# Attention stage: per-unit output moves, replicated query-stack loads, moved DVE evacuation and inversion points, start-up waits and the tile-step container

A Trainium2 kernel in raw Bass, reviewed for correctness before it was run.

## The reference

~~~python
import numpy as np
import jax
import jax.numpy as jnp
def _softmax(x, axis=-1):
    return jax.nn.softmax(x, axis=axis)
def _gelu(x):
    return jax.nn.gelu(x, approximate=True)
def _silu(x):
    return jax.nn.silu(x)
def _sigmoid(x):
    return jax.nn.sigmoid(x)
def _layernorm(x, axis=-1, eps=1e-05):
    m = jnp.mean(x, axis=axis, keepdims=True)
    v = jnp.var(x, axis=axis, keepdims=True)
    return (x - m) / jnp.sqrt(v + eps)
def _scatter_add(tgt, idx, src, axis=0):
    return tgt.at[idx].add(src)
def _segment_sum(src, seg, n):
    return jax.ops.segment_sum(src, seg, n)
kernel_name = 'mk_seq_postln_d1_jaxref_r4_94fb8f'
def setup_inputs(seed: int=0):
    np.random.seed(seed)
    _w = jnp.asarray
    def _L0_attn_setup():
        import math
        import jax, jax.numpy as jnp
        import numpy as np
        N_EMBD = 256
        N_HEAD = 16
        NUM_BUCKETS = 32
        MAX_DISTANCE = 128
        def _relative_position_bucket(relative_position, num_buckets=NUM_BUCKETS, max_distance=MAX_DISTANCE):
            rp = -jnp.minimum(relative_position, 0)
            max_exact = num_buckets // 2
            is_small = rp < max_exact
            rp_large = max_exact + (jnp.log(rp.astype(jnp.float32) / max_exact + 1e-10) / math.log(max_distance / max_exact) * (num_buckets - max_exact)).astype(jnp.int32)
            rp_large = jnp.minimum(rp_large, num_buckets - 1)
            return jnp.where(is_small, rp, rp_large)
        key = jax.random.key(seed)
        ks = jax.random.split(key, 6)
        B, T, C = (4, 512, N_EMBD)
        s_in = 1.0 / math.sqrt(C)
        x = jax.random.normal(ks[0], (B, T, C), dtype=jnp.float32)
        W_attn = jax.random.normal(ks[1], (3 * C, C), dtype=jnp.float32) * s_in
        b_attn = jnp.zeros((3 * C,), dtype=jnp.float32)
        W_proj = jax.random.normal(ks[2], (C, C), dtype=jnp.float32) * s_in
        b_proj = jnp.zeros((C,), dtype=jnp.float32)
        rel_emb = jax.random.normal(ks[3], (NUM_BUCKETS, N_HEAD), dtype=jnp.float32) * 0.02
        return {'x': x, 'W_attn': W_attn, 'b_attn': b_attn, 'W_proj': W_proj, 'b_proj': b_proj, 'rel_emb': rel_emb}
    _L0_attn_in = _L0_attn_setup()
    def _L0_ffn_setup():
        import jax, jax.numpy as jnp
        import numpy as np
        D_MODEL = 256
        HIDDEN = 1024
        N_ROUTING = 2
        key = jax.random.key(seed)
        ks = jax.random.split(key, 10)
        s = 0.02
        x = jax.random.normal(ks[0], (4, 1024, D_MODEL), dtype=jnp.float32)
        gate_w = jax.random.normal(ks[1], (N_ROUTING, D_MODEL), dtype=jnp.float32) * s
        w1 = jax.random.normal(ks[2], (N_ROUTING, D_MODEL, HIDDEN), dtype=jnp.float32) * s
        b1 = jax.random.normal(ks[3], (N_ROUTING, HIDDEN), dtype=jnp.float32) * s
        w2 = jax.random.normal(ks[4], (N_ROUTING, HIDDEN, D_MODEL), dtype=jnp.float32) * s
        b2 = jax.random.normal(ks[5], (N_ROUTING, D_MODEL), dtype=jnp.float32) * s
        sw1 = jax.random.normal(ks[6], (D_MODEL, HIDDEN), dtype=jnp.float32) * s
        sb1 = jax.random.normal(ks[7], (HIDDEN,), dtype=jnp.float32) * s
        sw2 = jax.random.normal(ks[8], (HIDDEN, D_MODEL), dtype=jnp.float32) * s
        sb2 = jax.random.normal(ks[9], (D_MODEL,), dtype=jnp.float32) * s
        return {'x': x, 'gate_w': gate_w, 'w1': w1, 'b1': b1, 'w2': w2, 'b2': b2, 'sw1': sw1, 'sb1': sb1, 'sw2': sw2, 'sb2': sb2}
    _L0_ffn_in = _L0_ffn_setup()
    _d = {'L0_attn_x': _L0_attn_in['x'], 'L0_attn_W_attn': _L0_attn_in['W_attn'], 'L0_attn_b_attn': _L0_attn_in['b_attn'], 'L0_attn_W_proj': _L0_attn_in['W_proj'], 'L0_attn_b_proj': _L0_attn_in['b_proj'], 'L0_attn_rel_emb': _L0_attn_in['rel_emb'], 'L0_ffn_gate_w': _L0_ffn_in['gate_w'], 'L0_ffn_w1': _L0_ffn_in['w1'], 'L0_ffn_b1': _L0_ffn_in['b1'], 'L0_ffn_w2': _L0_ffn_in['w2'], 'L0_ffn_b2': _L0_ffn_in['b2'], 'L0_ffn_sw1': _L0_ffn_in['sw1'], 'L0_ffn_sb1': _L0_ffn_in['sb1'], 'L0_ffn_sw2': _L0_ffn_in['sw2'], 'L0_ffn_sb2': _L0_ffn_in['sb2']}
    _x0 = _d['L0_attn_x']
    _d['L0_attn_x'] = jax.random.normal(jax.random.fold_in(jax.random.key(seed), 1), (4, 1024, 256), dtype=_x0.dtype)
    del _x0
    return _d
def reference(L0_attn_x, L0_attn_W_attn, L0_attn_b_attn, L0_attn_W_proj, L0_attn_b_proj, L0_attn_rel_emb, L0_ffn_gate_w, L0_ffn_w1, L0_ffn_b1, L0_ffn_w2, L0_ffn_b2, L0_ffn_sw1, L0_ffn_sb1, L0_ffn_sw2, L0_ffn_sb2):
    def _L0_attn_ref(x, W_attn, b_attn, W_proj, b_proj, rel_emb):
        import math
        import jax, jax.numpy as jnp
        import numpy as np
        N_EMBD = 256
        N_HEAD = 16
        NUM_BUCKETS = 32
        MAX_DISTANCE = 128
        def _relative_position_bucket(relative_position, num_buckets=NUM_BUCKETS, max_distance=MAX_DISTANCE):
            rp = -jnp.minimum(relative_position, 0)
            max_exact = num_buckets // 2
            is_small = rp < max_exact
            rp_large = max_exact + (jnp.log(rp.astype(jnp.float32) / max_exact + 1e-10) / math.log(max_distance / max_exact) * (num_buckets - max_exact)).astype(jnp.int32)
            rp_large = jnp.minimum(rp_large, num_buckets - 1)
            return jnp.where(is_small, rp, rp_large)
        B, T, C = x.shape
        H = N_HEAD
        D = C // H
        qkv = x @ W_attn.T + b_attn
        q, k, v = jnp.split(qkv, 3, axis=-1)
        q = q.reshape(B, T, H, D).transpose(0, 2, 1, 3)
        k = k.reshape(B, T, H, D).transpose(0, 2, 1, 3)
        v = v.reshape(B, T, H, D).transpose(0, 2, 1, 3)
        pos = jnp.arange(T)
        rel_pos = pos[None, :] - pos[:, None]
        buckets = _relative_position_bucket(rel_pos)
        rel_bias = rel_emb[buckets]
        rel_bias = rel_bias.transpose(2, 0, 1)[None]
        att = jnp.einsum('bhqd,bhkd->bhqk', q, k) * (1.0 / math.sqrt(D))
        att = att + rel_bias
        causal = jnp.tril(jnp.ones((T, T), dtype=bool))
        att = jnp.where(causal[None, None], att, -jnp.inf)
        att = jax.nn.softmax(att, axis=-1)
        y = jnp.einsum('bhqk,bhkd->bhqd', att, v)
        y = y.transpose(0, 2, 1, 3).reshape(B, T, C)
        y = y @ W_proj.T + b_proj
        return y
    def _L0_ffn_ref(x, gate_w, w1, b1, w2, b2, sw1, sb1, sw2, sb2):
        import jax, jax.numpy as jnp
        import numpy as np
        D_MODEL = 256
        HIDDEN = 1024
        N_ROUTING = 2
        B, S, D = x.shape
        xf = x.reshape(-1, D)
        gate_scores = xf @ gate_w.T
        gate_probs = jax.nn.softmax(gate_scores, axis=-1)
        top1 = jnp.argmax(gate_probs, axis=-1)
        one_hot = jax.nn.one_hot(top1, N_ROUTING, dtype=xf.dtype)
        masked = xf[None, :, :] * one_hot.T[:, :, None]
        h = jax.nn.relu(jnp.einsum('end,edh->enh', masked, w1) + b1[:, None, :])
        expert_out = jnp.einsum('enh,ehd->end', h, w2) + b2[:, None, :]
        routing_output = expert_out.sum(axis=0)
        shared = jax.nn.relu(xf @ sw1 + sb1) @ sw2 + sb2
        return (routing_output + shared).reshape(B, S, D)
    x = L0_attn_x
    x = _layernorm(x + _L0_attn_ref(x, L0_attn_W_attn, L0_attn_b_attn, L0_attn_W_proj, L0_attn_b_proj, L0_attn_rel_emb), axis=-1)
    x = _layernorm(x + _L0_ffn_ref(x, L0_ffn_gate_w, L0_ffn_w1, L0_ffn_b1, L0_ffn_w2, L0_ffn_b2, L0_ffn_sw1, L0_ffn_sb1, L0_ffn_sw2, L0_ffn_sb2), axis=-1)
    return x
_drawn_inputs = setup_inputs
def setup_inputs(seed=0):
    import zlib
    import numpy as np
    out = dict(_drawn_inputs(seed))
    spreads = {'L0_attn_b_attn': (0.0, 0.1), 'L0_attn_b_proj': (0.0, 0.1)}
    factors = {'L0_attn_rel_emb': 25.859, 'L0_ffn_b1': 5.17, 'L0_ffn_sb1': 6.774, 'L0_ffn_sb2': 2.81}
    for name, (base, spread) in spreads.items():
        noise = np.random.default_rng([zlib.crc32(name.encode()), seed]).standard_normal(out[name].shape)
        drawn = base * np.exp(spread * noise) if base else spread * noise
        out[name] = jnp.asarray(drawn.astype(out[name].dtype))
    for name, factor in factors.items():
        out[name] = (out[name] * factor).astype(out[name].dtype)
    return out
~~~

## The kernel before

This version passed the check below.

Parts that the change does not touch are left out, as marked.

~~~python
from contextlib import ExitStack
from types import SimpleNamespace
import numpy as np
import concourse.bass as bass
from concourse import mybir
F32 = mybir.dt.float32
F32R = mybir.dt.float32r
I32 = mybir.dt.int32
BF16 = mybir.dt.bfloat16
ALU = mybir.AluOpType
ACT = mybir.ActivationFunctionType
AX = mybir.AxisListType
P = 128
B, T, C = 4, 1024, 256
H, D = 16, 16
HID = 1024
E = 2
KC = C // P
TT = 512
NB = TT // P
TILES = B * T // TT
TPB = T // TT
HC = HID // P
UH = 4
UNITS = H // UH
KB = T // P
BUCKETS = 32
WIN = 2 * P
NPART = 3
STACK = 2 * NPART * D
GUARD = 3
KROWS = STACK + GUARD
EPS = 1e-5
MASKED = -1.0e30
EXP_TOP = 72.0
EXP_BOTTOM = 65.0
NORM_SLACK = 1.015
SELF_SLACK = 0.01
STEPS = []
# ... lines 40 to 52 left out
NSTEP = len(STEPS)
HALF_END = [sum(s[0] <= half for s in STEPS) for half in range(TPB)]
PAIRS = UH // 2
SLOTS = 3
PBUFS = 8
# ... lines 58 to 65 left out
NEAR_STEPS = [s for s in range(NSTEP) if near(STEPS[s])]
# ... lines 67 to 77 left out
def build(nc, x, w_attn, b_attn, w_proj, b_proj, rel_emb, gate_w, w1, b1, w2, b2, sw1, sb1, sw2, sb2,
          buckets, out):
    with ExitStack() as ctx:
        def sb(name, shape, dt=F32):
            return ctx.enter_context(nc.sbuf_tensor(name, shape, dt))
        def dram(name, shape, dt):
            return nc.dram_tensor(name, shape, dt, kind="Internal").ap()
# ... lines 85 to 93 left out
        slots = ctx.enter_context(nc.psum_tensor("slots", [P, SLOTS, 2, TT], F32))
        o_ps = ctx.enter_context(nc.psum_tensor("o_ps", [P, 2, TT], F32))
        TILE_BYTES = NB * C * 4
# ... lines 97 to 103 left out
        with ExitStack() as held:
            bias_t = held.enter_context(nc.sbuf_tensor("bias_t", [P, H, WIN], F32))
            wide = held.enter_context(nc.sbuf_tensor("wide", [1, 1], I32))
# ... lines 107 to 113 left out
def region(nc, ctx, name, size):
    at = -(-nc.sbuf_base // 32) * 32
    ctx.enter_context(nc.sbuf_tensor(name, [P, size // 4], F32))
# ... lines 117 to 119 left out
PRODUCTS = [(0, 0), (0, 1), (1, 0)]
# ... lines 121 to 125 left out
def project_in(nc, slots, o_ps, ident, wp_hi, wp_lo, bp_row, v_all, shared_at, bias_t, wide, qk_d, guard_d,
               x_tiles, w_attn, b_attn, w_proj, b_proj, rel_emb, buckets):
    HG = H // KC
    with ExitStack() as ctx:
        def sb(name, shape, dt=F32):
            return ctx.enter_context(nc.sbuf_tensor(name, shape, dt))
        def sem(name):
            return ctx.enter_context(nc.semaphore(name))
# ... lines 134 to 143 left out
        NC = 2 * KC
# ... lines 145 to 156 left out
        bias_rows = nc.dram_tensor("bias_rows", [P, H, 3 * P], F32, kind="Internal").ap()
# ... lines 158 to 179 left out
        with nc.Block() as block:
            @block.sync
            def _(sp):
                sp.dma_start(stage_w[:, 0:6, :], w_attn.rearrange("(n p) c -> p n c", p=P)).then_inc(ld_w, 16)
                sp.dma_start(x_in[:, 0], x_tiles[:, 0]).then_inc(x_ld[0], 16)
                sp.dma_start(x_in[:, 1], x_tiles[:, 1]).then_inc(x_ld[1], 16)
                sp.dma_start(qkb_row[:, :], b_attn[0:2 * C].rearrange("(n p) -> n p", p=P)).then_inc(ld_small, 16)
                sp.dma_start(bv_row[:, :], b_attn[2 * C:3 * C].partition_broadcast(P)).then_inc(ld_small, 16)
# ... lines 188 to 195 left out
                sp.dma_start(bias_rows.rearrange("p h x -> h p x"),
                             by_dist[:, :].unsqueeze(1).to_broadcast([H, P, 3 * P])).then_inc(dist_out, 16)
                sp.wait_ge(dist_out, 16)
                skew = bass.AP(bias_rows.tensor, P, [[3 * P * H - 1, P], [3 * P, H], [1, WIN]])
                sp.dma_start(bias_t[:, :, :], skew).then_inc(bias_in, 16)
                def body(b, before, after):
                    for t in range(TPB):
# ... lines 203 to 207 left out
                        for c in range(NC):
                            dst = qk_d[bass.ds(b, 1), c, :, :, TT * t:TT * t + TT].rearrange("o n p t -> p (o n) t")
                            sp.wait_ge(part3, NC * n + c + 1)
                            sp.dma_start(dst, parts[:, t, c]).then_inc(stored[t], 16)
                rolled(sp, B - 1, body)
                for t in range(TPB):
# ... lines 214 to 216 left out
                sp.dma_start(guard_d[:, 0].rearrange("b h (a n) -> (h a) b n", a=TPB),
                             fill[:, :].unsqueeze(1).to_broadcast([H * TPB, B, TT])).then_inc(guard_out, 16)
                sp.wait_ge(guard_out, 32)
            @block.gpsimd
            def _(pool):
# ... lines 222 to 236 left out
                pool.affine_select(out=bias_t[:, :, :], in_=bias_t[:, :, :], compare_op=ALU.is_ge, fill=MASKED,
                                   base=0, pattern=[[0, H], [1, WIN]], channel_multiplier=-1).then_inc(bias_ok, 1)
            @block.scalar
            def _(act):
# ... lines 241 to 253 left out
                def body(b, before, after):
                    for t in range(TPB):
                        n = TPB * b + t
                        second.t = t
                        for c in range(NC):
# ... lines 259 to 264 left out
                            nc.scalar.activation(qk_f[:, c], slots[:, 1 + c // 2, c % 2], ACT.Identity,
                                                 bias=qk_bias[:, c:c + 1],
                                                 scale=float(D) ** -0.5 if c < KC else 1.0).then_inc(qk_ev, 1)
                            act.wait_ge(qk_ev, m + 1)
                            if c == 0 and before:
# ... lines 270 to 278 left out
            def _(dve):
# ... lines 280 to 297 left out
                def take_norms(n):
                    dve.wait_ge(norm_ps, n + 1)
                    dve.tensor_reduce(top_norm[:, bass.ds(n, 1)], norm_bank, AX.X, ALU.max).then_inc(normed, 1)
                    dve.tensor_reduce(low_self[:, bass.ds(n, 1)], self_bank, AX.X, ALU.min).then_inc(normed, 1)
                def low_x(n, t):
                    dve.wait_ge(xt_h, n + 1)
                    dve.tensor_tensor(xt[1][:, t], slots[:, 0], xt[0][:, t].bitcast(F32), ALU.subtract).then_inc(xt_l, 1)
                low_x(0, 0)
                def body(b, before, after):
                    for t in range(TPB):
# ... lines 308 to 325 left out
                        dve.tensor_tensor(v_all[:, bass.ds(NB * n, NB), :],
                                          o_ps[:, :, :].rearrange("p a (k c) -> p (a k) c", c=C),
                                          bv_row[:, :].unsqueeze(1).to_broadcast([P, NB, C]), ALU.add).then_inc(v_ev, 1)
                rolled(dve, B - 1, body)
                take_norms(TILES - 1)
# ... lines 331 to 340 left out
                def done(ins):
                    steps[0] += 1
                    ins.then_inc(wide_ok, 1)
                    dve.wait_ge(wide_ok, steps[0])
                Q2, K2, BIAS, SELF, SQUARE, ROOT, RAW, GUARD_F, LOW1, LOW2, LOW3, FITS = range(12)
                dve.wait_ge(top_ps, 3)
# ... lines 347 to 362 left out
                dve.wait_ge(guard_ps, 1)
                dve.tensor_copy(fill[:, :], o_ps[0:H * TPB, 0, 0:1].to_broadcast([H * TPB, TT])).then_inc(filled, 1)
            @block.tensor
            def _(pe):
# ... lines 367 to 380 left out
                pe.wait_ge(qkb_ok, 1)
                def turn(n, t):
                    pe.wait_ge(x_ld[t], 16 * (n // TPB + 1) if isinstance(n, int) else 16 * (turn.b + 1))
                    if not (isinstance(n, int) and n == 0):
                        pe.wait_ge(xt_l, n)
# ... lines 386 to 439 left out
def exact_maxima(nc, slots, o_ps, ident, bias_t, wide, qk_d, guard_d):
    HG = H // KC
    STEPS_C = HG * KB
    PARTS_DMAS = 9
    with ExitStack() as ctx:
        def sb(name, shape, dt=F32):
            return ctx.enter_context(nc.sbuf_tensor(name, shape, dt))
        def sem(name):
            return ctx.enter_context(nc.semaphore(name))
# ... lines 449 to 457 left out
        with nc.Block() as block:
            @block.sync
            def _(sp):
                rows = qk_d.rearrange("b c n (d h) t -> b c (n d) h t", h=HG)
                with sp.If(sp.value_load(wide[:, :], min_val=0, max_val=1) != 0):
                    sp.sem_inc(neg_out, 16 * GUARD)
                    with sp.Fori(0, B) as b:
                        with sp.Fori(0, KC) as c:
                            q_rows = rows[bass.ds(b, 1), bass.ds(c, 1)].rearrange("o e r h t -> (o e r) h t")
                            k_rows = rows[bass.ds(b, 1), bass.ds(KC + c, 1)].rearrange("o e r h t -> (o e r) h t")
                            for u in range(HG // UH):
# ... lines 469 to 471 left out
                                for n in (3, 2, 1):
                                    sp.dma_start(k_all[to:to + D * n], k_rows[0:D * n, heads]).then_inc(all_ld, 16)
                                    to += D * n
                                for r, part in enumerate((0, 0, 0, 1, 1, 2)):
# ... lines 476 to 478 left out
                        for part in range(GUARD):
                            sp.dma_start(guard_d[bass.ds(b, 1), part].rearrange("o h (k q) -> (o h k) q", q=P),
                                         neg_parts[:, part]).then_inc(neg_out, 16)
                    sp.wait_ge(neg_out, 16 * GUARD * (B + 1))
            @block.vector
# ... lines 484 to 551 left out
def attend(nc, slots, o_ps, v_all, bias_t, y_t, qk_d, guard_d, shared_at, shared_w, shared_raw, sw1, sw2, tile):
    with ExitStack() as ctx:
        def sb(name, shape, dt=F32):
            return ctx.enter_context(nc.sbuf_tensor(name, shape, dt))
        def sem(name):
            return ctx.enter_context(nc.semaphore(name))
        v_st = sb("v_st", [P, UNITS, KB, UH, 2 * D])
        q_st = sb("q_st", [P, 2, UH, T], BF16)
        k_st = sb("k_st", [P, 2, UH, T], BF16)
        probs = sb("probs", [P, PBUFS, 2, TT])
        o_sb = overlay(nc, "o_sb", [P, UNITS, T], F32, shared_at)
        sums = sb("sums", [UH * UNITS * KB, P])
        rsums = sb("rsums", [UH * UNITS * KB, P])
        rs_row = sb("rs_row", [P, KC, T])
        rsum_d = nc.dram_tensor("rsum_d", [UH, UNITS, T], F32, kind="Internal").ap()
        ones_ok = sem("ones_ok"); kones_ok = sem("kones_ok"); v_in = sem("v_in")
        st_ld = [sem("st_ld0"), sem("st_ld1")]
        s_ps = sem("s_ps"); biased = sem("biased"); exped = sem("exped"); pv_read = sem("pv_read"); o_ev = sem("o_ev")
        y_out = sem("y_out"); sum_in = sem("sum_in"); rsum_ok = sem("rsum_ok"); rs_out = sem("rs_out")
        sw_ld = sem("sw_ld"); sw_high = sem("sw_high"); sw_low = sem("sw_low")
        rs_in = sem("rs_in"); y_norm = sem("y_norm"); passed = sem("passed_b")
        SU = NSTEP * PAIRS
        SB = SU * UNITS
        ST_DMAS = 10
        NEAR_U = len(NEAR_STEPS) * PAIRS
        HG = H // KC
        EVAC1, EVAC0, REST = (1, 1), (4, 0), (3, 1)
        KEEP = 8
        with nc.Block() as block:
            @block.sync
            def _(sp):
                rows = qk_d.rearrange("b c n (d h) t -> b c (n d) h t", h=HG)
                def load_stacks(b, g):
                    buf, h0 = g % 2, UH * (g % 2)
                    q_rows = rows[bass.ds(b, 1), g // 2].rearrange("o r h t -> (o r) h t")
                    k_rows = rows[bass.ds(b, 1), KC + g // 2].rearrange("o r h t -> (o r) h t")
                    guards = guard_d[bass.ds(b, 1)].rearrange("o g h t -> (o g) h t")
                    if g >= 2:
                        sp.wait_ge(s_ps, SB * b + SU * (g - 1))
                    elif not (isinstance(b, int) and b == 0):
                        sp.wait_ge(s_ps, SB * b - SU * (1 - g))
                    to = 0
                    for n in (3, 2, 1):
                        sp.dma_start(k_st[to:to + D * n, buf], k_rows[0:D * n, h0:h0 + UH]).then_inc(st_ld[buf], 16)
                        to += D * n
                    for r, part in enumerate((0, 0, 0, 1, 1, 2)):
                        sp.dma_start(q_st[D * r:D * r + D, buf], q_rows[D * part:D * part + D, h0:h0 + UH]
                                     ).then_inc(st_ld[buf], 16)
                    sp.dma_start(q_st[STACK:KROWS, buf], guards[:, UH * g:UH * g + UH]).then_inc(st_ld[buf], 16)
                def move_outputs(b):
                    dst = sp.snap(b * T) if not isinstance(b, int) else b * T
                    sp.wait_ge(o_ev, 2 * UNITS * (b + 1))
                    for j in range(UH):
                        sp.dma_start(sums[UNITS * KB * j:UNITS * KB * (j + 1), :],
                                     o_sb[32 * j + D:32 * j + D + 1].rearrange("o g (k q) -> o (g k) q", q=P)
                                     ).then_inc(sum_in, 16)
                    for j in range(UH):
                        for g2 in range(2):
                            base = D * (UH * g2 + j)
                            sp.dma_start(y_t[base:base + D, :, bass.ds(dst, T)],
                                         o_sb[32 * j:32 * j + D, g2::2, :]).then_inc(y_out, 16)
                    sp.wait_ge(rsum_ok, b + 1)
                    sp.dma_start(rsum_d.rearrange("j g (k q) -> (j g k) q", q=P), rsums[:, :]).then_inc(rs_out, 16)
                    sp.wait_ge(rs_out, 16 * (b + 1))
                    sp.wait_ge(y_norm, b + 1)
                    for j in range(UH):
                        for g2 in range(2):
                            base = D * (UH * g2 + j)
                            sp.dma_start(rs_row[base:base + D], rsum_d[j, g2::2, :].partition_broadcast(D)
                                         ).then_inc(rs_in, 16)
                sp.wait_ge(kones_ok, 2)
                load_stacks(0, 0)
                load_stacks(0, 1)
                for i, src in enumerate((sw1, sw2)):
                    sp.dma_start(shared_raw[:, i].rearrange("p (k c) -> p k c", c=src.shape[1]),
                                 src.rearrange("(k p) c -> p k c", p=P)).then_inc(sw_ld, 16)
                def body(b, before, after):
                    if before:
                        move_outputs(b - 1)
                    load_stacks(b, 2)
                    load_stacks(b, 3)
                    if after:
                        load_stacks(b + 1, 0)
                        load_stacks(b + 1, 1)
                    else:
                        sp.wait_ge(v_in, UNITS * B)
                        tile.first_x(sp)
                rolled(sp, B - 1, body)
                move_outputs(B - 1)
            @block.gpsimd
            def _(pool):
                pool.memset(k_st[STACK:KROWS], 1.0).then_inc(kones_ok, 1)
                pool.wait_ge(kones_ok, 1)
                pool.sem_inc(kones_ok, 1)
                pool.sem_inc(y_norm, 1)
                def divide(b):
                    pool.wait_ge(rs_in, 16 * KEEP * (b + 1))
                    pool.wait_ge(y_out, 16 * KEEP * (b + 1))
                    y = y_t[:, :, bass.ds(b * T, T)]
                    pool.tensor_tensor(y, y, rs_row[:, :, :], ALU.mult).then_inc(y_norm, 1)
                def body(b, before, after):
                    if before:
                        divide(b - 1)
                rolled(pool, B - 1, body)
                tile.residual(pool, 0)
                tile.low_y(pool, 0)
                divide(B - 1)
            @block.scalar
            def _(act):
                def body(b, before, after):
                    for g in range(UNITS):
                        for s in range(NSTEP):
                            w = sum(x_[2] for x_ in STEPS[s][1])
                            for pair in range(PAIRS):
                                k = SU * g + PAIRS * s + pair
                                if s in NEAR_STEPS:
                                    act.wait_ge(biased, NEAR_U * (UNITS * b + g) + PAIRS * NEAR_STEPS.index(s) + pair + 1)
                                else:
                                    act.wait_ge(s_ps, SB * b + k + 1)
                                if k >= PBUFS or before:
                                    act.wait_ge(pv_read, SB * b + k - PBUFS + 1)
                                nc.scalar.activation(probs[:, k % PBUFS, :, 0:w], slots[:, k % SLOTS, :, 0:w],
                                                     ACT.Exp).then_inc(exped, 1)
                rolled(act, B - 1, body)
                act.wait_ge(v_in, UNITS * B)
                act.wait_ge(y_norm, 2)
                tile.high_y(act, 0)
                act.wait_ge(sw_ld, 32)
                act.wait_ge(y_out, 16 * KEEP * B)
                act.wait_ge(sum_in, 16 * UH * B)
                nc.scalar.activation(shared_w[0][:, 0], shared_raw[:, 0], ACT.Copy).then_inc(sw_high, 1)
                tile.root1(act, 0)
                nc.scalar.activation(shared_w[0][:, 1], shared_raw[:, 1], ACT.Copy).then_inc(sw_high, 1)
                tile.high_x1(act, 0)
            @block.vector
            def _(dve):
                dve.memset(v_st[:, :, :, :, :].rearrange("p g k h d -> p (g k h) d")[:, :, D:2 * D], 1.0).then_inc(ones_ok, 1)
                def load_v(b, g):
                    src = v_all[:, bass.ds(KB * b, KB), UH * D * g:UH * D * (g + 1)]
                    dve.tensor_copy(v_st[:, g, :, :, 0:D], src.rearrange("p k (h d) -> p k h d", d=D)).then_inc(v_in, 1)
                def evacuate(b, g, half):
                    dve.wait_ge(pv_read, SB * b + SU * g + PAIRS * HALF_END[half])
                    if g == 0 and half == 0 and not (isinstance(b, int) and b == 0):
                        dve.wait_ge(y_out, 16 * KEEP * b)
                        dve.wait_ge(sum_in, 16 * UH * b)
                    dve.tensor_copy(o_sb[:, g, TT * half:TT * half + TT], o_ps[:, half]).then_inc(o_ev, 1)
                def invert(b):
                    dve.wait_ge(sum_in, 16 * UH * (b + 1))
                    dve.wait_ge(y_norm, b + 1)
                    dve.reciprocal(rsums[:, :], sums[:, :]).then_inc(rsum_ok, 1)
                def shared_low(i):
                    dve.wait_ge(sw_high, i + 1)
                    dve.tensor_tensor(shared_w[1][:, i], shared_raw[:, i], shared_w[0][:, i].bitcast(F32), ALU.subtract).then_inc(sw_low, 1)
                for g in range(UNITS):
                    load_v(0, g)
                def between(b, g, s, pair, before, after):
                    if (s, pair) == EVAC1:
                        if g >= 1:
                            evacuate(b, g - 1, 1)
                        elif before:
                            evacuate(b - 1, UNITS - 1, 1)
                    if (s, pair) == EVAC0:
                        evacuate(b, g, 0)
                    if (s, pair) == REST:
                        if g >= 1 and after:
                            load_v(b + 1, g - 1)
                        if g == 0 and before:
                            load_v(b, UNITS - 1)
                            invert(b - 1)
                def body(b, before, after):
                    for g in range(UNITS):
                        for s in range(NSTEP):
                            if s in NEAR_STEPS:
                                for pair in range(PAIRS):
                                    k = SU * g + PAIRS * s + pair
                                    dve.wait_ge(s_ps, SB * b + k + 1)
                                    h0 = UH * g + 2 * pair
                                    for col, w, first in near(STEPS[s]):
                                        tile = slots[:, k % SLOTS, :, col:col + w]
                                        ins = dve.tensor_tensor(tile, tile, bias_t[:, h0:h0 + 2, first:first + w], ALU.add)
                                    ins.then_inc(biased, 1)
                                    between(b, g, s, pair, before, after)
                            else:
                                for pair in range(PAIRS):
                                    between(b, g, s, pair, before, after)
# ... lines 737 to 745 left out
            def _(pe):
                def scores(b, i, pair, first):
                    g, s = i // NSTEP, i % NSTEP
                    half, blocks = STEPS[s]
                    buf = g % 2
                    k = PAIRS * i + pair
                    if s == 0 and pair == 0:
                        pe.wait_ge(st_ld[buf], 16 * ST_DMAS * (2 * b + g // 2 + 1))
                    if k >= SLOTS:
                        pe.wait_ge(exped, SB * b + k - SLOTS + 1)
# ... lines 756 to 766 left out
                def outputs(b, i, before):
# ... lines 768 to 772 left out
                    if first:
                        if s == 0:
                            pe.wait_ge(v_in, UNITS * b + g + 1)
                        if before or g:
                            pe.wait_ge(o_ev, 2 * (UNITS * b + g) + half - 1)
                    pe.wait_ge(exped, SB * b + k + PAIRS)
                    for i2, (j, q, w, col) in enumerate(blocks):
                        for j2 in range(UH):
# ... lines 781 to 783 left out
                            if i2 == len(blocks) - 1 and j2 % 2:
                                ins.then_inc(pv_read, 1)
                pe.wait_ge(kones_ok, 1)
                pe.wait_ge(ones_ok, 1)
                AHEAD = 2
                for i in range(AHEAD):
                    for pair in range(PAIRS):
                        if PAIRS * i + pair < SLOTS:
                            scores(0, i, pair, True)
                def ahead(b, i, pair, before, after):
                    n = UNITS * NSTEP
                    if i < n:
                        scores(b, i, pair, not before)
                    elif after:
                        scores(b + 1, i - n, pair, False)
                def body(b, before, after):
                    for i in range(UNITS * NSTEP):
                        ahead(b, i + 1, 1, before, after)
                        ahead(b, i + 2, 0, before, after)
                        outputs(b, i, before)
                rolled(pe, B - 1, body)
                pe.wait_ge(exped, SB * B)
                tile.project(pe, 0)
                tile.turn(pe, 0)
M = 1 + E
NQ = M * HC
def tile_steps(nc, ctx, slots, ident, y_t, wp_hi, wp_lo, bp_row, work_at, TILE_BYTES, x_tiles):
    def sb(name, shape, dt=F32):
        return ctx.enter_context(nc.sbuf_tensor(name, shape, dt))
    def sem(name):
        return ctx.enter_context(nc.semaphore(name))
    x_sb, x1, x1k, base = (overlay(nc, name, [P, NB, C], F32, work_at + TILE_BYTES * i)
                           for i, name in enumerate(("x_sb", "x1", "x1k", "base")))
    yh, yl, xt_hi, xt_lo = (overlay(nc, name, [P, KC, TT], F32R, work_at + TILE_BYTES * (4 + i))
                            for i, name in enumerate(("yh", "yl", "x1t_hi", "x1t_lo")))
    x_sb, x1, x1k, base, yh, yl, xt_hi, xt_lo = (x_[:, :, :] for x_ in (x_sb, x1, x1k, base, yh, yl, xt_hi, xt_lo))
    eps_c = sb("eps_c", [P, 1])
    stats = sb("stats", [P, NB, 6]); mv = sb("mv", [P, NB, 2]); sd = sb("sd", [P, NB]); rstd = sb("rstd", [P, NB])
    two_banks = slots[:, 1]
    x_ld2 = sem("x_ld2"); yh_ok = sem("yh_ok"); yl_ok = sem("yl_ok"); xb_ok = sem("xb_ok"); proj_ps = sem("proj_ps")
    r_ok = sem("r_ok"); st_ok = sem("st_ok"); mv_ok = sem("mv_ok"); sd_ok = sem("sd_ok"); rstd_ok = sem("rstd_ok")
    x1_ok = sem("x1_ok"); xt_ps2 = sem("xt_ps2"); xh_ok = sem("xh_ok"); xl_ok = sem("xl_ok")
    eps_ok = sem("eps_ok"); passed = sem("passed_1")
    x1k_ok = sem("x1k_ok"); l1_ps = sem("l1_ps")
    def first(t):
        return isinstance(t, int) and t == 0
    def first_x(sp):
        sp.dma_start(x_sb, x_tiles[:, 0]).then_inc(x_ld2, 16)
    def residual(pool, t):
        pool.wait_ge(x_ld2, 16 * (t + 1))
        pool.tensor_tensor(x_sb, x_sb, bp_row[:, :].unsqueeze(1).to_broadcast([P, NB, C]), ALU.add).then_inc(xb_ok, 1)
    def low_y(pool, t):
        pool.wait_ge(yh_ok, t + 1)
        pool.tensor_tensor(yl, y_t[:, :, token(t)], yh.bitcast(F32), ALU.subtract).then_inc(yl_ok, 1)
    def high_y(act, t):
        if not first(t):
            act.wait_ge(proj_ps, t)
        nc.scalar.activation(yh, y_t[:, :, token(t)], ACT.Copy).then_inc(yh_ok, 1)
    def root1(act, t):
        act.wait_ge(mv_ok, NB * (t + 1))
        nc.scalar.activation(sd[:, :], mv[:, :, 1], ACT.Sqrt, bias=eps_c[:, 0:1]).then_inc(sd_ok, 1)
    def high_x1(act, t):
        act.wait_ge(xt_ps2, t + 1)
        if not first(t):
            act.wait_ge(l1_ps, NQ * t)
        nc.scalar.activation(xt_hi, two_banks, ACT.Copy).then_inc(xh_ok, 1)
    def norm1(dve, t):
        if first(t):
            dve.memset(eps_c[:, :], EPS).then_inc(eps_ok, 1)
            dve.wait_ge(eps_ok, 1)
        dve.wait_ge(proj_ps, t + 1)
        dve.wait_ge(xb_ok, t + 1)
        if not first(t):
            dve.wait_ge(x1k_ok, t)
            dve.wait_ge(xt_ps2, t)
        dve.tensor_tensor(x1, two_banks.rearrange("p a (k c) -> p (a k) c", c=C), x_sb, ALU.add).then_inc(r_ok, 1)
        dve.wait_ge(r_ok, t + 1)
        for k in range(NB):
            dve.bn_stats(stats[:, k], x1[:, k]).then_inc(st_ok, 1)
        dve.wait_ge(st_ok, NB * (t + 1))
        dve.sem_inc(passed, 1)
        for k in range(NB):
            dve.bn_aggr(mv[:, k], stats[:, k]).then_inc(mv_ok, 1)
    def norm1_end(dve, t):
        dve.wait_ge(sd_ok, t + 1)
        dve.reciprocal(rstd[:, :], sd[:, :]).then_inc(rstd_ok, 1)
        dve.wait_ge(rstd_ok, t + 1)
        for k in range(NB):
            dve.tensor_scalar(x1[:, k], x1[:, k], mv[:, k, 0:1], rstd[:, k:k + 1], ALU.subtract, ALU.mult
                              ).then_inc(x1_ok, 1)
    def low_x1(dve, t):
        dve.wait_ge(xh_ok, t + 1)
        dve.tensor_tensor(xt_lo, two_banks, xt_hi.bitcast(F32), ALU.subtract).then_inc(xl_ok, 1)
    def project(pe, t):
        pe.wait_ge(yl_ok, t + 1)
        if not first(t):
            pe.wait_ge(xl_ok, t)
        for k in range(NB):
            for i, (a, w) in enumerate(PRODUCTS):
                for kc in range(KC):
                    ins = pe.matmul(slots[:, 1, k // 2, C * (k % 2):C * (k % 2) + C],
                                    (yh, yl)[a][:, kc, P * k:P * k + P], (wp_hi, wp_lo)[w][:, kc, :],
                                    start=(i == 0 and kc == 0), stop=(i == 2 and kc == KC - 1))
        ins.then_inc(proj_ps, 1)
    def turn(pe, t):
        pe.wait_ge(x1_ok, NB * (t + 1))
        for kc in range(KC):
            for k in range(NB):
                ins = pe.transpose(slots[:, 1, kc, P * k:P * k + P], x1[:, k, P * kc:P * kc + P], ident[:, :])
        ins.then_inc(xt_ps2, 1)
    return SimpleNamespace(
        x_sb=x_sb, x1=x1, x1k=x1k, base=base, xt_hi=xt_hi, xt_lo=xt_lo, eps_c=eps_c, x_tiles=x_tiles,
        x_ld2=x_ld2, r_ok=r_ok, x1_ok=x1_ok, xl_ok=xl_ok, x1k_ok=x1k_ok, l1_ps=l1_ps,
        first_x=first_x, residual=residual, low_y=low_y, high_y=high_y, root1=root1, high_x1=high_x1, norm1=norm1,
        norm1_end=norm1_end, low_x1=low_x1, project=project, turn=turn)
def feed_forward(nc, ctx, slots, o_ps, shared_w, out_tiles, gate_w, w1, w2, b1s, b2s, tile):
    def sb(name, shape, dt=F32):
        return ctx.enter_context(nc.sbuf_tensor(name, shape, dt))
    def sem(name):
        return ctx.enter_context(nc.semaphore(name))
    x_sb, x1, x1k, base, xt_hi, xt_lo = tile.x_sb, tile.x1, tile.x1k, tile.base, tile.xt_hi, tile.xt_lo
    x_ld2, r_ok, x1_ok, xl_ok = tile.x_ld2, tile.r_ok, tile.x1_ok, tile.xl_ok
    x1k_ok, l1_ps, eps_c = tile.x1k_ok, tile.l1_ps, tile.eps_c
    b1_d = [b1s[0]] + [b1s[1][e] for e in range(E)]
    b2_d = [b2s[0]] + [b2s[1][e] for e in range(E)]
    b1_c = sb("b1_c", [P, M, HC])
    b2_r = sb("b2_r", [P, M, C])
# ... lines 911 to 935 left out
    acc_bank = [slots[:, 2, 0, 0:C], slots[:, 2, 1, 0:C], o_ps[:, 0, 0:C], o_ps[:, 1, 0:C]]
    def w1_of(m, part):
        return (shared_w[part][:, 0] if m == 0 else experts_w[part][:, m - 1, 0]).rearrange("p (k h) -> p k h", h=HID)
    def w2_of(m, part):
        return (shared_w[part][:, 1] if m == 0 else experts_w[part][:, m - 1, 1]).rearrange("p (k c) -> p k c", c=C)
    def piece(n, of):
        e, k = n // 4, n % 4
        return of[:, e, k // 2, HID * (k % 2):HID * (k % 2) + HID]
    LAST = TILES - 1
    LN2_AT, PROJ_AT, LN1_AT = 4, 8, 11
    CONST_AT, LATE_AT, BASE_AT = 18, 20, 22
    SPLIT_AT = 1
    def tiles(eng, body):
        rolled(eng, LAST, body)
    with nc.Block() as block:
        @block.sync
        def _(sp):
# ... lines 953 to 959 left out
            for n in range(E * 4):
                e, k = n // 4, n % 4
                if k < 2:
                    src = w1[e][P * k:P * k + P, :]
                    sp.dma_start(piece(n, experts_raw), src).then_inc(w_ld[n], 16)
                else:
                    src = w2[e][TT * (k - 2):TT * (k - 2) + TT, :].rearrange("(k p) c -> p k c", p=P)
                    sp.dma_start(piece(n, experts_raw).rearrange("p (k c) -> p k c", c=C), src).then_inc(w_ld[n], 16)
            sp.sem_inc(stored, 16)
            def load_x(t):
                sp.wait_ge(r_ok, t)
                sp.dma_start(x_sb, at_tile(tile.x_tiles, t)).then_inc(x_ld2, 16)
            def store(t):
                sp.wait_ge(o_ok, NB * (t + 1))
# ... lines 974 to 983 left out
        def _(pool):
            pool.sem_inc(x1k_ok, 1)
            def prepare(t):
                tile.residual(pool, t)
                tile.low_y(pool, t)
                pool.wait_ge(x1_ok, NB * (t + 1))
                pool.wait_ge(base_ok, NB * t)
                pool.wait_ge(const_ok, 1)
                pool.tensor_tensor(x1k, x1, base0[:, :].unsqueeze(1).to_broadcast([P, NB, C]), ALU.add).then_inc(x1k_ok, 1)
            def body(t, before, after):
                if after:
# ... lines 995 to 997 left out
        def _(act):
# ... lines 999 to 1002 left out
            def root2(t):
                act.wait_ge(mv2_ok, NB * (t + 1))
                nc.scalar.activation(sd2[:, :], mv2[:, :, 1], ACT.Sqrt, bias=eps_c[:, 0:1]).then_inc(sd2_ok, 1)
            def body(t, before, after):
                for q in range(NQ):
                    n = NQ * t + q
                    act.wait_ge(l1_ps, n + 1)
                    if q >= 2 or before:
                        act.wait_ge(hl_ok, n - 1)
# ... lines 1012 to 1032 left out
        def _(dve):
            def gate(t):
                dve.wait_ge(x1_ok, NB * (t + 1))
                for e in range(E):
                    for k in range(NB):
# ... lines 1038 to 1059 left out
            def add_late():
# ... lines 1061 to 1065 left out
                dve.wait_ge(base_ok, NB)
                dve.tensor_tensor(y2[:, :, :], y2[:, :, :], base, ALU.add).then_inc(late_ok, 1)
                dve.wait_ge(late_ok, 1)
            def add_base(t):
                dve.wait_ge(m_ok, t + 1)
                dve.wait_ge(x1k_ok, t + 1)
                for k in range(NB):
                    dve.scalar_tensor_tensor(base[:, k], dbase[:, :], of1[:, k:k + 1], x1k[:, k], ALU.mult, ALU.add
# ... lines 1074 to 1149 left out
        def _(pe):
            def constants():
                pe.wait_ge(rbl_ok, 1)
                pe.wait_ge(w_lo_ok, E * 4)
                pe.wait_ge(r_ok, 2)
                for e in range(E):
                    for k in range(HC):
# ... lines 1157 to 1162 left out
            def hidden(t, q, before):
                m, hc = q // HC, q % HC
                n = NQ * t + q
                if q == 0:
                    pe.wait_ge(xl_ok, t + 1)
                if m and not hc and not before:
                    pe.wait_ge(w_lo_ok, 4 * m - 2)
                if q >= 2 or before:
                    pe.wait_ge(hf_ok, n - 1)
                for i, (a, w) in enumerate(PRODUCTS):
                    for kc in range(KC):
                        ins = pe.matmul(l1_bank[q % 2], w1_of(m, w)[:, kc, P * hc:P * hc + P],
                                        (xt_hi, xt_lo)[a][:, kc, :],
                                        start=(i == 0 and kc == 0), stop=(i == 2 and kc == KC - 1))
                ins.then_inc(l1_ps, 1)
            def output(t, q, before):
                m, hc = q // HC, q % HC
# ... lines 1180 to 1211 left out
_INS = ['L0_attn_x', 'L0_attn_W_attn', 'L0_attn_b_attn', 'L0_attn_W_proj', 'L0_attn_b_proj', 'L0_attn_rel_emb',
        'L0_ffn_gate_w', 'L0_ffn_w1', 'L0_ffn_b1', 'L0_ffn_w2', 'L0_ffn_b2', 'L0_ffn_sw1', 'L0_ffn_sb1',
        'L0_ffn_sw2', 'L0_ffn_sb2']
def kernel(**inputs):
# ... lines 1216 to 1219 left out
    for name in _INS:
        arrays[name] = np.ascontiguousarray(inputs[name])
        args.append(nc.dram_tensor(name, arrays[name].shape, F32, kind="ExternalInput").ap())
    arrays["buckets"] = bucket_rows()
    args.append(nc.dram_tensor("buckets", arrays["buckets"].shape, F32, kind="ExternalInput").ap())
    args.append(nc.dram_tensor("out", (B, T, C), F32, kind="ExternalOutput").ap())
# ... lines 1226 to 1228 left out
~~~

## The change

The change spreads the output traffic of the attention stage over the batch. Each unit's head outputs go to `y_t` as soon as that unit is evacuated, tracked by its own semaphore, instead of eight transfers at the batch boundary. The six query-part loads per stack become three broadcast loads, SP no longer waits for the ones rows of `k_st`, and the first evacuation and the inversion of the sums move later in unit 0, so DVE does not stall on the sums transfer. `SimpleNamespace` gives way to a small class with the same fields.

~~~diff
--- before.py
+++ after.py
@@ -1,6 +1,5 @@
 from contextlib import ExitStack
-from types import SimpleNamespace
 import numpy as np
 import concourse.bass as bass
 from concourse import mybir
 F32 = mybir.dt.float32
@@ -566,18 +565,18 @@
         rsum_d = nc.dram_tensor("rsum_d", [UH, UNITS, T], F32, kind="Internal").ap()
         ones_ok = sem("ones_ok"); kones_ok = sem("kones_ok"); v_in = sem("v_in")
         st_ld = [sem("st_ld0"), sem("st_ld1")]
         s_ps = sem("s_ps"); biased = sem("biased"); exped = sem("exped"); pv_read = sem("pv_read"); o_ev = sem("o_ev")
-        y_out = sem("y_out"); sum_in = sem("sum_in"); rsum_ok = sem("rsum_ok"); rs_out = sem("rs_out")
+        y_out = [sem(f"y_out{g}") for g in range(UNITS)]; sum_in = sem("sum_in"); rsum_ok = sem("rsum_ok"); rs_out = sem("rs_out")
         sw_ld = sem("sw_ld"); sw_high = sem("sw_high"); sw_low = sem("sw_low")
         rs_in = sem("rs_in"); y_norm = sem("y_norm"); passed = sem("passed_b")
         SU = NSTEP * PAIRS
         SB = SU * UNITS
-        ST_DMAS = 10
+        ST_DMAS = 7
         NEAR_U = len(NEAR_STEPS) * PAIRS
         HG = H // KC
-        EVAC1, EVAC0, REST = (1, 1), (4, 0), (3, 1)
-        KEEP = 8
+        EVAC1, EVAC0, EVAC0_FIRST, REST, INVERT = (1, 1), (4, 0), (6, 1), (3, 1), (6, 0)
+        RS_DMAS = 2 * UH
         with nc.Block() as block:
             @block.sync
             def _(sp):
                 rows = qk_d.rearrange("b c n (d h) t -> b c (n d) h t", h=HG)
@@ -593,24 +592,29 @@
                     to = 0
                     for n in (3, 2, 1):
                         sp.dma_start(k_st[to:to + D * n, buf], k_rows[0:D * n, h0:h0 + UH]).then_inc(st_ld[buf], 16)
                         to += D * n
-                    for r, part in enumerate((0, 0, 0, 1, 1, 2)):
-                        sp.dma_start(q_st[D * r:D * r + D, buf], q_rows[D * part:D * part + D, h0:h0 + UH]
-                                     ).then_inc(st_ld[buf], 16)
+                    to = 0
+                    for part, times in ((0, 3), (1, 2), (2, 1)):
+                        src = q_rows[D * part:D * part + D, h0:h0 + UH].rearrange("d h t -> d (h t)")
+                        sp.dma_start(q_st[to:to + D * times, buf].rearrange("r h t -> r (h t)"),
+                                     src.unsqueeze(0).to_broadcast([times, D, UH * T])).then_inc(st_ld[buf], 16)
+                        to += D * times
                     sp.dma_start(q_st[STACK:KROWS, buf], guards[:, UH * g:UH * g + UH]).then_inc(st_ld[buf], 16)
-                def move_outputs(b):
+                def move_unit(b, g):
                     dst = sp.snap(b * T) if not isinstance(b, int) else b * T
+                    sp.wait_ge(o_ev, 2 * (UNITS * b + g + 1))
+                    for j in range(UH):
+                        base = D * (UH * (g % 2) + j)
+                        sp.dma_start(y_t[base:base + D, g // 2, bass.ds(dst, T)], o_sb[32 * j:32 * j + D, g, :]
+                                     ).then_inc(y_out[g], 16)
+                def move_sums(b):
                     sp.wait_ge(o_ev, 2 * UNITS * (b + 1))
                     for j in range(UH):
                         sp.dma_start(sums[UNITS * KB * j:UNITS * KB * (j + 1), :],
                                      o_sb[32 * j + D:32 * j + D + 1].rearrange("o g (k q) -> o (g k) q", q=P)
                                      ).then_inc(sum_in, 16)
-                    for j in range(UH):
-                        for g2 in range(2):
-                            base = D * (UH * g2 + j)
-                            sp.dma_start(y_t[base:base + D, :, bass.ds(dst, T)],
-                                         o_sb[32 * j:32 * j + D, g2::2, :]).then_inc(y_out, 16)
+                def spread_sums(b):
                     sp.wait_ge(rsum_ok, b + 1)
                     sp.dma_start(rsum_d.rearrange("j g (k q) -> (j g k) q", q=P), rsums[:, :]).then_inc(rs_out, 16)
                     sp.wait_ge(rs_out, 16 * (b + 1))
                     sp.wait_ge(y_norm, b + 1)
@@ -618,36 +622,42 @@
                         for g2 in range(2):
                             base = D * (UH * g2 + j)
                             sp.dma_start(rs_row[base:base + D], rsum_d[j, g2::2, :].partition_broadcast(D)
                                          ).then_inc(rs_in, 16)
-                sp.wait_ge(kones_ok, 2)
                 load_stacks(0, 0)
                 load_stacks(0, 1)
                 for i, src in enumerate((sw1, sw2)):
                     sp.dma_start(shared_raw[:, i].rearrange("p (k c) -> p k c", c=src.shape[1]),
                                  src.rearrange("(k p) c -> p k c", p=P)).then_inc(sw_ld, 16)
                 def body(b, before, after):
                     if before:
-                        move_outputs(b - 1)
+                        move_sums(b - 1)
+                        move_unit(b - 1, UNITS - 1)
+                        spread_sums(b - 1)
                     load_stacks(b, 2)
+                    move_unit(b, 0)
                     load_stacks(b, 3)
+                    move_unit(b, 1)
                     if after:
                         load_stacks(b + 1, 0)
+                    move_unit(b, 2)
+                    if after:
                         load_stacks(b + 1, 1)
                     else:
                         sp.wait_ge(v_in, UNITS * B)
                         tile.first_x(sp)
                 rolled(sp, B - 1, body)
-                move_outputs(B - 1)
+                move_sums(B - 1)
+                move_unit(B - 1, UNITS - 1)
+                spread_sums(B - 1)
             @block.gpsimd
             def _(pool):
                 pool.memset(k_st[STACK:KROWS], 1.0).then_inc(kones_ok, 1)
-                pool.wait_ge(kones_ok, 1)
-                pool.sem_inc(kones_ok, 1)
                 pool.sem_inc(y_norm, 1)
                 def divide(b):
-                    pool.wait_ge(rs_in, 16 * KEEP * (b + 1))
-                    pool.wait_ge(y_out, 16 * KEEP * (b + 1))
+                    pool.wait_ge(rs_in, 16 * RS_DMAS * (b + 1))
+                    for g in range(UNITS):
+                        pool.wait_ge(y_out[g], 16 * UH * (b + 1))
                     y = y_t[:, :, bass.ds(b * T, T)]
                     pool.tensor_tensor(y, y, rs_row[:, :, :], ALU.mult).then_inc(y_norm, 1)
                 def body(b, before, after):
                     if before:
@@ -676,9 +686,10 @@
                 act.wait_ge(v_in, UNITS * B)
                 act.wait_ge(y_norm, 2)
                 tile.high_y(act, 0)
                 act.wait_ge(sw_ld, 32)
-                act.wait_ge(y_out, 16 * KEEP * B)
+                for g in range(UNITS):
+                    act.wait_ge(y_out[g], 16 * UH * B)
                 act.wait_ge(sum_in, 16 * UH * B)
                 nc.scalar.activation(shared_w[0][:, 0], shared_raw[:, 0], ACT.Copy).then_inc(sw_high, 1)
                 tile.root1(act, 0)
                 nc.scalar.activation(shared_w[0][:, 1], shared_raw[:, 1], ACT.Copy).then_inc(sw_high, 1)
@@ -690,10 +701,10 @@
                     src = v_all[:, bass.ds(KB * b, KB), UH * D * g:UH * D * (g + 1)]
                     dve.tensor_copy(v_st[:, g, :, :, 0:D], src.rearrange("p k (h d) -> p k h d", d=D)).then_inc(v_in, 1)
                 def evacuate(b, g, half):
                     dve.wait_ge(pv_read, SB * b + SU * g + PAIRS * HALF_END[half])
-                    if g == 0 and half == 0 and not (isinstance(b, int) and b == 0):
-                        dve.wait_ge(y_out, 16 * KEEP * b)
+                    if half == 0 and not (isinstance(b, int) and b == 0):
+                        dve.wait_ge(y_out[g], 16 * UH * b)
                         dve.wait_ge(sum_in, 16 * UH * b)
                     dve.tensor_copy(o_sb[:, g, TT * half:TT * half + TT], o_ps[:, half]).then_inc(o_ev, 1)
                 def invert(b):
                     dve.wait_ge(sum_in, 16 * UH * (b + 1))
@@ -709,16 +720,17 @@
                         if g >= 1:
                             evacuate(b, g - 1, 1)
                         elif before:
                             evacuate(b - 1, UNITS - 1, 1)
-                    if (s, pair) == EVAC0:
+                    if (s, pair) == (EVAC0 if g else EVAC0_FIRST):
                         evacuate(b, g, 0)
                     if (s, pair) == REST:
                         if g >= 1 and after:
                             load_v(b + 1, g - 1)
                         if g == 0 and before:
                             load_v(b, UNITS - 1)
-                            invert(b - 1)
+                    if (s, pair) == INVERT and g == 0 and before:
+                        invert(b - 1)
                 def body(b, before, after):
                     for g in range(UNITS):
                         for s in range(NSTEP):
                             if s in NEAR_STEPS:
@@ -806,8 +818,10 @@
                 tile.project(pe, 0)
                 tile.turn(pe, 0)
 M = 1 + E
 NQ = M * HC
+class TileSteps:
+    pass
 def tile_steps(nc, ctx, slots, ident, y_t, wp_hi, wp_lo, bp_row, work_at, TILE_BYTES, x_tiles):
     def sb(name, shape, dt=F32):
         return ctx.enter_context(nc.sbuf_tensor(name, shape, dt))
     def sem(name):
@@ -890,13 +904,35 @@
         for kc in range(KC):
             for k in range(NB):
                 ins = pe.transpose(slots[:, 1, kc, P * k:P * k + P], x1[:, k, P * kc:P * kc + P], ident[:, :])
         ins.then_inc(xt_ps2, 1)
-    return SimpleNamespace(
-        x_sb=x_sb, x1=x1, x1k=x1k, base=base, xt_hi=xt_hi, xt_lo=xt_lo, eps_c=eps_c, x_tiles=x_tiles,
-        x_ld2=x_ld2, r_ok=r_ok, x1_ok=x1_ok, xl_ok=xl_ok, x1k_ok=x1k_ok, l1_ps=l1_ps,
-        first_x=first_x, residual=residual, low_y=low_y, high_y=high_y, root1=root1, high_x1=high_x1, norm1=norm1,
-        norm1_end=norm1_end, low_x1=low_x1, project=project, turn=turn)
+    steps = TileSteps()
+    steps.x_sb = x_sb
+    steps.x1 = x1
+    steps.x1k = x1k
+    steps.base = base
+    steps.xt_hi = xt_hi
+    steps.xt_lo = xt_lo
+    steps.eps_c = eps_c
+    steps.x_tiles = x_tiles
+    steps.x_ld2 = x_ld2
+    steps.r_ok = r_ok
+    steps.x1_ok = x1_ok
+    steps.xl_ok = xl_ok
+    steps.x1k_ok = x1k_ok
+    steps.l1_ps = l1_ps
+    steps.first_x = first_x
+    steps.residual = residual
+    steps.low_y = low_y
+    steps.high_y = high_y
+    steps.root1 = root1
+    steps.high_x1 = high_x1
+    steps.norm1 = norm1
+    steps.norm1_end = norm1_end
+    steps.low_x1 = low_x1
+    steps.project = project
+    steps.turn = turn
+    return steps
 def feed_forward(nc, ctx, slots, o_ps, shared_w, out_tiles, gate_w, w1, w2, b1s, b2s, tile):
     def sb(name, shape, dt=F32):
         return ctx.enter_context(nc.sbuf_tensor(name, shape, dt))
     def sem(name):
~~~

## The check

The check is the build for the chip, then a run in the instruction-level simulator with its race detector on. The run must end, and the outputs must be finite and agree with the reference within bounds. The ways it can end:

A. it passes
B. a data race: two accesses to the same memory (SBUF, PSUM or DRAM) that nothing orders, a PSUM bank conflict among them
C. a semaphore race: a wait that different increments can meet, or an increment or clear that is not ordered with a wait and can change what the wait sees
D. deadlock or hang: instructions wait on each other for ever, whether the build finds the cycle, the simulator stops, or the run times out
E. NaN or inf turns up in an output or on the way
F. wrong values: finite, but they differ from the reference by more than the check allows
G. a read of memory that was never written or still holds another tile's data, or an access out of bounds
H. the build refuses the kernel: no space, an operand or instruction that the hardware rules do not allow, or a check of the builder such as low-precision accumulation
I. the chip stops the program with an error

## The review, before the run

**Query stack loads (least trusted).** The source is `src.unsqueeze(0).to_broadcast([times, D, UH * T])`, for example [3, 16, 4096]. The destination is `q_st[to:to + D * times, buf]` flattened to [48, 4096].
- Rows land at 0–47 (part 0), 48–79 (part 1) and 80–95 (part 2), the same as the old `(0, 0, 0, 1, 1, 2)`. Merging `(h t)` is legal because the heads are T apart and four adjacent ones are taken.
- The ranks differ. The old sums transfer already pairs [32, 128] with [1, 32, 128], so strict shape equality is not demanded, but that case differs only by a unit dim.
- The Trainium skill's DMA page lets a source repeat, and says SBUF partitions must come from dim 0. The destination as written keeps its 48 partitions in dim 0. A builder that splits 48 into 3×16, or refuses the pair, is the remaining risk.

**`st_ld` counts.** Three K loads, three Q loads and one guard load make 7, matching `ST_DMAS = 7`. PE waits 112·(2b + g//2 + 1). Each buffer is loaded twice per batch, and a reload follows the `s_ps` wait for the previous user. Safe.

**`kones_ok`.** The memset covers partitions 96–98 of `k_st`; SP's K loads cover 0–95. PE still has `pe.wait_ge(kones_ok, 1)`. The initial `y_norm` increment needs nothing from the memset. Safe.

**`o_sb`.**
- `move_unit(b, g)` waits `o_ev` ≥ 2(4b+g+1), exactly the value after `evacuate(b, g, 1)`, since DVE evacuates in the order (g,0), (g,1), (g+1,0).
- `evacuate(b, g, 0)` now waits `y_out[g]` ≥ 64b and `sum_in` ≥ 64b for every g. The half-1 write follows on the same engine.
- ACT waits all four `y_out[g]` ≥ 256 and `sum_in` ≥ 256 before `shared_w[0]` is written.

**`y_out` split.** Each unit issues four increments of 16 per batch. The next batch's moves for that unit come after an evacuation that waited for the previous total, so no wait can be met by a mixture of two batches. `divide` waits for all four units at 64(b+1). `rs_in` still has 8 DMAs, matching `RS_DMAS`.

**`y_t` mapping.** Old: partition base D(UH·g2+j), column c from unit g2+2c. New: g%2 and g//2. These are identical. Moves of batch b and the divide of batch b−1 touch different columns.

**`sums`, `rsums`, `rs_row`, `rsum_d`.** SP waits `rsum_ok` ≥ b in `spread_sums(b-1)` before `move_sums(b)` overwrites `sums`. `invert(b)` waits `y_norm` ≥ b+1, so the previous divide, and hence all earlier `rs_in` reads, are over. `rs_row` is protected by SP's own `y_norm` wait.

**Deadlock, SP in order.**
- `move_unit(b,0)` needs DVE at unit 1 step 1. PE gets there on stack (b,1), loaded earlier; stack (b,2) is issued first.
- `move_unit(b,1)` needs unit 2, whose stack is loaded. `move_unit(b,2)` needs unit 3, whose stack is also loaded. (b+1,0) is issued before that wait, so PE's look-ahead at the end of the batch is fed.
- At the next batch, `move_sums` needs the evacuation at (1,1) and `spread_sums` needs `invert` at (6,0) of unit 0. PE runs that unit on stack (b,0), and (b,1) is already issued. No cycle.
- `evacuate(b,3,0)` needs `move_unit(b-1,3)`, which SP issues before `spread_sums(b-1)`.
- The causal packing gives about 3 steps for half 0 and 7 for half 1, so `(6, 0)` and `(6, 1)` exist and lie after half 0 ends. PE reuses that bank only in the next unit, behind its `o_ev` wait.
- After the loop SP runs `move_sums`, `move_unit(B-1, 3)` and `spread_sums`, completing all counts.

**Container.** Functions stored on a `TileSteps` instance are not bound, so the calls keep their arguments. Every old field is copied. Three more semaphores and a few more `snap` registers are small costs.

**Numerics.** The values and their order of arithmetic are unchanged.

Chances: A 77%, B 5%, C 2%, D 3%, E 1%, F 3%, G 1%, H 7%, I 1%.

Forecast: A

## The result

The version passed the check.

## Why

The run ended with the right values and no race report. Both this version and the one before it passed, but no run with a part left out is shown. The orderings below are therefore read from the code, and every slip named is not run.

**Query stack.** `src.unsqueeze(0).to_broadcast([times, D, UH * T])` puts the repeat outermost. Read in order, it matches rows `to` to `to + D * times` of `q_st`:
- Part 0 fills rows 0–47, part 1 rows 48–79 and part 2 rows 80–95, the rows of the old `(0, 0, 0, 1, 1, 2)`.
- They still face the K rows laid down for `n in (3, 2, 1)`.

With `unsqueeze(1)` the copies would interleave, so query rows would meet the wrong key rows and the values would be wrong. The pass shows that the builder and simulator take a [3, 16, 4096] source against a [48, 4096] destination and that the values come out right.

**Load count.** Three K, three Q and one guard transfer make 7, or 112 per load. PE waits `16 * ST_DMAS * (2 * b + g // 2 + 1)`. Had `ST_DMAS` stayed at 10, PE's first wait would ask for 160. SP's next load into that buffer, `load_stacks(0, 2)`, first waits on `s_ps` for unit 0's scores, so neither would move.

**Dropped start-up wait.** The memset writes partitions 96–98 of `k_st`, while the K loads write 48 + 32 + 16 = 96 partitions from 0. They share no bytes, and PE keeps `pe.wait_ge(kones_ok, 1)`.

**`o_sb` reuse.** `move_unit(b, g)` waits for `o_ev` at 2(4b + g + 1), which `evacuate(b, g, 1)` brings about. The reverse direction is `dve.wait_ge(y_out[g], 16 * UH * b)` beside `sum_in`, now for every unit with `half == 0`. The half-1 copy comes later on DVE. Had the old `g == 0` condition stayed with `y_out[g]`, DVE would not have waited on `y_out[g]` for units 1–3.

**Semaphore totals.** Each unit has its own `y_out[g]`, raised by 64 per batch. The next batch's moves for that unit follow an evacuation that waited for the previous total. No threshold can be filled by a mixture of batches. `divide` and ACT wait on all four counters, ACT at 256 each before it writes `shared_w[0]`, which by the name `shared_at` lies over `o_sb`; its placement is in left-out lines.

**SP order.** In code order SP has `load_stacks(b, 2)`, `move_unit(b, 0)`, `load_stacks(b, 3)`, `move_unit(b, 1)`, then `load_stacks(b + 1, 0)`, `move_unit(b, 2)`. Each move needs DVE at `EVAC1` of the following unit, whose stack SP has already issued. With `move_unit(b, 2)` ahead of `load_stacks(b, 3)`, SP would wait on unit 3's DVE work while holding back unit 3's stack, a deadlock.

**Sums.** At the start of a batch SP issues `move_sums(b - 1)` before `spread_sums(b - 1)`, which waits on `rsum_ok`. `invert` at (6, 0) waits for those sums and for an earlier divide, or for the initial `y_norm` increment in the first case. Swapping the two SP calls would deadlock. That `(6, 0)` and `(6, 1)` are real steps rests on left-out lines; causal areas give 2.5 and 6.5 widths of 512, so about ten steps. The run's end agrees, since a missing evacuation would leave `o_ev` short.

The evidence does not settle whether the change is faster, nor how the left-out DVE tail is written.

## On a chip

The simulator pass does not settle how the chip's DMA engines divide the broadcast Q loads. The Trainium skill's page "DMA: Bandwidth & Descriptors" says that a leading repeat dim of c copies confines a transfer to at most c engines, so loads carried with outer dims of 3 or 2 may use only that many. The same page takes SBUF partitions from dim 0 alone, which the destination as written in the code respects; no chip run is shown.

## The review in hindsight

The forecast was right. What decided it was walking SP's calls in order and setting each `move_unit` wait against the stack already issued, together with recounting every changed threshold: 7 loads, 64 per unit and batch, and 8 `rs_in` transfers. The extension of the `y_out[g]` wait to every unit was traced to the buffer it protects, and the dropped `kones_ok` wait was closed by partition numbers.

It put the most doubt on the rank mismatch of the broadcast transfer and left a chance for a build refusal. The pass closes that for the build and the simulator. The row order was compared correctly, but the review did not say that the place of `unsqueeze(0)` is what secures it. That is a gap in explanation, not an error.

The step count of about ten came from the causal areas, because the step list was among the left-out lines. The run is consistent with it.

## What to carry to other kernels

When one bulk transfer is split into per-unit transfers, give each unit its own completion semaphore and check that the wait before reuse covers every unit, not only the first. When transfers are moved within one in-order queue, set each wait in that queue against the loads still behind it, because a wait that needs a later load never ends. When several loads become one broadcast load, recount the semaphore total and check that the repeat dim sits where the old row order had it. The Trainium skill's page "DMA: Bandwidth & Descriptors" also warns that a small leading repeat dim limits the engines used, so fewer transfers need not be faster.
